# Graph attention: softmax denominators from a ones column in V, in-place exponentials in `prob`, and repacked SBUF scratch and weight staging

A Trainium2 kernel in raw Bass, reviewed for correctness before it was run.

## The reference

~~~python
import numpy as np
import jax
import jax.numpy as jnp
def _softmax(x, axis=-1):
    return jax.nn.softmax(x, axis=axis)
def _gelu(x):
    return jax.nn.gelu(x, approximate=True)
def _silu(x):
    return jax.nn.silu(x)
def _sigmoid(x):
    return jax.nn.sigmoid(x)
def _layernorm(x, axis=-1, eps=1e-05):
    m = jnp.mean(x, axis=axis, keepdims=True)
    v = jnp.var(x, axis=axis, keepdims=True)
    return (x - m) / jnp.sqrt(v + eps)
def _scatter_add(tgt, idx, src, axis=0):
    return tgt.at[idx].add(src)
def _segment_sum(src, seg, n):
    return jax.ops.segment_sum(src, seg, n)
kernel_name = 'mk_adj_resnorm_d2_adj_r2_614392'
def setup_inputs(seed: int=0):
    np.random.seed(seed)
    _w = jnp.asarray
    def _rec_inputs():
        import jax
        import jax.numpy as jnp
        _gk = jax.random.key(seed)
        x = -0.0001538 + 1 * jax.random.normal(jax.random.fold_in(_gk, 1), (32, 256, 384), jnp.float32)
        _w = (1.0 + jnp.arange(256, dtype=jnp.float32)) ** (-0.5)
        _w = _w / _w.mean()
        _pij = jnp.clip(0.0625 * _w[:, None] * _w[None, :], 0.0, 1.0)
        _a = jax.random.uniform(jax.random.fold_in(_gk, 2), (32, 256, 256)) < _pij
        _af = _a.astype(jnp.float32)
        adj = _af
        return (x, adj)
    x, adj = _rec_inputs()
    def _L0_gnn_setup():
        import jax, jax.numpy as jnp
        import numpy as np
        LN_EPS = 1e-12
        def _digcn_forward(hidden_state, adjacency_matrix, Wl, bl, Ws, bs, Wr, br, ln_w, ln_b):
            B, S, D = hidden_state.shape
            temper = jnp.asarray(D, jnp.float32) ** 0.5
            i = jnp.arange(S)
            upper = (i[None, :] > i[:, None]).astype(hidden_state.dtype)
            lower = (i[None, :] < i[:, None]).astype(hidden_state.dtype)
            def layer(h, params):
                wl, b_l, ws, b_s, wr, b_r, g, beta = params
                u = jnp.einsum('bid,bjd->bij', h, h) / temper
                a = jax.nn.softmax(u, axis=-1)
                delta = a * adjacency_matrix
                attn = delta / (jnp.sum(delta, axis=-1, keepdims=True) + 1e-10)
                hl = h @ wl.T + b_l
                hs = h @ ws.T + b_s
                hr = h @ wr.T + b_r
                diag_a = jnp.diagonal(attn, axis1=1, axis2=2)
                ctx = jnp.einsum('bij,bjd->bid', attn * upper, hl) + diag_a[..., None] * hs + jnp.einsum('bij,bjd->bid', attn * lower, hr)
                mean = ctx.mean(-1, keepdims=True)
                var = ctx.var(-1, keepdims=True)
                o = (ctx - mean) / jnp.sqrt(var + LN_EPS) * g + beta
                return (jax.nn.relu(o), None)
            out, _ = jax.lax.scan(layer, hidden_state, (Wl, bl, Ws, bs, Wr, br, ln_w, ln_b))
            return out
        key = jax.random.key(seed)
        ks = jax.random.split(key, 6)
        B, S, D, L = (8, 512, 384, 2)
        scale = (1.0 / D) ** 0.5
        hidden_state = jax.random.normal(ks[0], (B, S, D), jnp.float32)
        adjacency_matrix = (jax.random.uniform(ks[1], (B, S, S)) < 0.05).astype(jnp.float32)
        Wl = jax.random.normal(ks[2], (L, D, D), jnp.float32) * scale
        Ws = jax.random.normal(ks[3], (L, D, D), jnp.float32) * scale
        Wr = jax.random.normal(ks[4], (L, D, D), jnp.float32) * scale
        bl = jnp.zeros((L, D), jnp.float32)
        bs = jnp.zeros((L, D), jnp.float32)
        br = jnp.zeros((L, D), jnp.float32)
        ln_w = jnp.ones((L, D), jnp.float32)
        ln_b = jnp.zeros((L, D), jnp.float32)
        return dict(hidden_state=hidden_state, adjacency_matrix=adjacency_matrix, Wl=Wl, bl=bl, Ws=Ws, bs=bs, Wr=Wr, br=br, ln_w=ln_w, ln_b=ln_b)
    _L0_gnn_all = _L0_gnn_setup()
    _L0_gnn_in = {k: v for k, v in _L0_gnn_all.items() if k in ('Wl', 'bl', 'Ws', 'bs', 'Wr', 'br', 'ln_w', 'ln_b')}
    del _L0_gnn_all
    def _L1_gnn_setup():
        import jax, jax.numpy as jnp
        import numpy as np
        B, N, D, H = (8, 512, 384, 12)
        HD = D // H
        def _split_heads(x):
            b, n, _ = x.shape
            return x.reshape(b, n, H, HD).transpose(0, 2, 1, 3)
        key = jax.random.key(seed)
        ks = jax.random.split(key, 10)
        input_graph = jax.random.normal(ks[0], (B, N, D), dtype=jnp.float32)
        u = jax.random.uniform(ks[1], (B, N, N), dtype=jnp.float32)
        keep = jax.random.uniform(ks[2], (B, N, N)) < 0.15
        adj = jnp.where(keep, u, 0.0)
        s = 1.0 / np.sqrt(D)
        Wq = jax.random.normal(ks[3], (D, D), dtype=jnp.float32) * s
        bq = jnp.zeros((D,), dtype=jnp.float32)
        Wk = jax.random.normal(ks[4], (D, D), dtype=jnp.float32) * s
        bk = jnp.zeros((D,), dtype=jnp.float32)
        Wv = jax.random.normal(ks[5], (D, D), dtype=jnp.float32) * s
        bv = jnp.zeros((D,), dtype=jnp.float32)
        beta = jnp.asarray(0.1, dtype=jnp.float32)
        return {'input_graph': input_graph, 'adj': adj, 'Wq': Wq, 'bq': bq, 'Wk': Wk, 'bk': bk, 'Wv': Wv, 'bv': bv, 'beta': beta}
    _L1_gnn_all = _L1_gnn_setup()
    _L1_gnn_in = {k: v for k, v in _L1_gnn_all.items() if k in ('Wq', 'bq', 'Wk', 'bk', 'Wv', 'bv', 'beta')}
    del _L1_gnn_all
    return {'x': x, 'adj': adj, 'L0_gnn_Wl': _L0_gnn_in['Wl'], 'L0_gnn_bl': _L0_gnn_in['bl'], 'L0_gnn_Ws': _L0_gnn_in['Ws'], 'L0_gnn_bs': _L0_gnn_in['bs'], 'L0_gnn_Wr': _L0_gnn_in['Wr'], 'L0_gnn_br': _L0_gnn_in['br'], 'L0_gnn_ln_w': _L0_gnn_in['ln_w'], 'L0_gnn_ln_b': _L0_gnn_in['ln_b'], 'L1_gnn_Wq': _L1_gnn_in['Wq'], 'L1_gnn_bq': _L1_gnn_in['bq'], 'L1_gnn_Wk': _L1_gnn_in['Wk'], 'L1_gnn_bk': _L1_gnn_in['bk'], 'L1_gnn_Wv': _L1_gnn_in['Wv'], 'L1_gnn_bv': _L1_gnn_in['bv'], 'L1_gnn_beta': _L1_gnn_in['beta']}
def reference(x, adj, L0_gnn_Wl, L0_gnn_bl, L0_gnn_Ws, L0_gnn_bs, L0_gnn_Wr, L0_gnn_br, L0_gnn_ln_w, L0_gnn_ln_b, L1_gnn_Wq, L1_gnn_bq, L1_gnn_Wk, L1_gnn_bk, L1_gnn_Wv, L1_gnn_bv, L1_gnn_beta):
    import jax
    import jax.numpy as jnp
    def _L0_gnn_ref(hidden_state, adjacency_matrix, Wl, bl, Ws, bs, Wr, br, ln_w, ln_b):
        import jax, jax.numpy as jnp
        import numpy as np
        LN_EPS = 1e-12
        def _digcn_forward(hidden_state, adjacency_matrix, Wl, bl, Ws, bs, Wr, br, ln_w, ln_b):
            B, S, D = hidden_state.shape
            temper = jnp.asarray(D, jnp.float32) ** 0.5
            i = jnp.arange(S)
            upper = (i[None, :] > i[:, None]).astype(hidden_state.dtype)
            lower = (i[None, :] < i[:, None]).astype(hidden_state.dtype)
            def layer(h, params):
                wl, b_l, ws, b_s, wr, b_r, g, beta = params
                u = jnp.einsum('bid,bjd->bij', h, h) / temper
                a = jax.nn.softmax(u, axis=-1)
                delta = a * adjacency_matrix
                attn = delta / (jnp.sum(delta, axis=-1, keepdims=True) + 1e-10)
                hl = h @ wl.T + b_l
                hs = h @ ws.T + b_s
                hr = h @ wr.T + b_r
                diag_a = jnp.diagonal(attn, axis1=1, axis2=2)
                ctx = jnp.einsum('bij,bjd->bid', attn * upper, hl) + diag_a[..., None] * hs + jnp.einsum('bij,bjd->bid', attn * lower, hr)
                mean = ctx.mean(-1, keepdims=True)
                var = ctx.var(-1, keepdims=True)
                o = (ctx - mean) / jnp.sqrt(var + LN_EPS) * g + beta
                return (jax.nn.relu(o), None)
            out, _ = jax.lax.scan(layer, hidden_state, (Wl, bl, Ws, bs, Wr, br, ln_w, ln_b))
            return out
        return _digcn_forward(hidden_state, adjacency_matrix, Wl, bl, Ws, bs, Wr, br, ln_w, ln_b)
    def _L1_gnn_ref(input_graph, adj, Wq, bq, Wk, bk, Wv, bv, beta):
        import jax, jax.numpy as jnp
        import numpy as np
        B, N, D, H = (8, 512, 384, 12)
        HD = D // H
        def _split_heads(x):
            b, n, _ = x.shape
            return x.reshape(b, n, H, HD).transpose(0, 2, 1, 3)
        q = _split_heads(input_graph @ Wq + bq)
        k = _split_heads(input_graph @ Wk + bk)
        v = _split_heads(input_graph @ Wv + bv)
        scores = jnp.einsum('bhqd,bhkd->bhqk', q, k) / jnp.sqrt(jnp.asarray(HD, input_graph.dtype))
        adj_e = adj[:, None, :, :]
        scores = scores + beta * adj_e
        scores = jnp.where(adj_e > 0, scores, jnp.asarray(-9000000000000000.0, scores.dtype))
        probs = jax.nn.softmax(scores, axis=-1)
        out = jnp.einsum('bhqk,bhkd->bhqd', probs, v)
        return out.transpose(0, 2, 1, 3).reshape(input_graph.shape[0], input_graph.shape[1], D)
    x = _layernorm(x + _L0_gnn_ref(x, adj, L0_gnn_Wl, L0_gnn_bl, L0_gnn_Ws, L0_gnn_bs, L0_gnn_Wr, L0_gnn_br, L0_gnn_ln_w, L0_gnn_ln_b), axis=-1)
    x = _layernorm(x + _L1_gnn_ref(x, adj, L1_gnn_Wq, L1_gnn_bq, L1_gnn_Wk, L1_gnn_bk, L1_gnn_Wv, L1_gnn_bv, L1_gnn_beta), axis=-1)
    return x
_drawn_inputs = setup_inputs
def setup_inputs(seed=0):
    import zlib
    import numpy as np
    out = dict(_drawn_inputs(seed))
    spreads = {'L0_gnn_bl': (0.0, 0.1),
     'L0_gnn_bs': (0.0, 0.1),
     'L0_gnn_br': (0.0, 0.1),
     'L0_gnn_ln_w': (1.0, 0.2),
     'L0_gnn_ln_b': (0.0, 0.1),
     'L1_gnn_bq': (0.0, 0.319),
     'L1_gnn_bk': (0.0, 0.8),
     'L1_gnn_bv': (0.0, 0.1)}
    factors = {}
    for name, (base, spread) in spreads.items():
        noise = np.random.default_rng([zlib.crc32(name.encode()), seed]).standard_normal(out[name].shape)
        drawn = base * np.exp(spread * noise) if base else spread * noise
        out[name] = jnp.asarray(drawn.astype(out[name].dtype))
    for name, factor in factors.items():
        out[name] = (out[name] * factor).astype(out[name].dtype)
    return out
~~~

## The kernel before

This version passed the check below.

Parts that the change does not touch are left out, as marked.

~~~python
from contextlib import ExitStack
import numpy as np
import concourse.bass as bass
from concourse import mybir
F32 = mybir.dt.float32
F32R = mybir.dt.float32r
BF16 = mybir.dt.bfloat16
F16 = mybir.dt.float16
ALU = mybir.AluOpType
ACT = mybir.ActivationFunctionType
AX = mybir.AxisListType
P = 128
NH = 12
VP = 3
SLOTS = 3
EPS_GRAPH = 1e-12
EPS_NORM = 1e-5
EPS_ATTN = 1e-10
MASKED = -9000000000000000.0
BIG = 3.0e38
PARTS = ((0, 0), (0, 1), (1, 0))
ORDER = {
    "pe": """
        late_weights.10 late_attend.9 late_weights.11 q.0 late_attend.10 late_attend.11 q.1 q.2 k.0 turn_h.0 k.1
        turn_h.1 k.2 v.0 turn_h.2 v.1 b_scores.0 b_proj.0 turn_x.0 b_proj.1 b_proj.2 b_turn.0 b_proj.3 b_proj.4
        scores.0 turn_x.1 turn_x.2 scores.1 weights.0 b_proj.5 scores.2 a_scores.0 b_mix.0 weights.1 scores.3
        attend.0 b_mix.1 scores.4 attend.1 weights.2 a_proj.0 scores.5 weights.3 a_proj.1 attend.2 scores.6
        a_proj.2 attend.3 a_turn.0 weights.4 scores.7 a_proj.3 weights.5 attend.4 scores.8 weights.6 attend.5
        a_proj.4 weights.7 attend.6 scores.9 a_proj.5 weights.8 turn_y.0 scores.10 attend.7 a_mix.0 weights.9
        attend.8 scores.11 turn_y.1 a_mix.1 turn_y.2""",
# ... lines 31 to 49 left out
STAGE_D = ("late_weights", "late_attend", "c_sum", "c_stat", "c_norm", "c_apply", "c_store")
STAGE_C = ("q", "k", "v", "scores", "weights", "attend")
# ... lines 52 to 64 left out
def graph_attention_kernel(nc, x, adj, wl, ws, wr, bl, bs, br, ln_w, ln_b,
                           wq, wk, wv, bq, bk, bv, beta, out):
    NB, S, D = x.shape
    NT = S // P
    NC = D // P
    HD = D // NH
    HPG = P // HD
    LAYERS = wl.shape[0]
    TEMPER = float(D) ** -0.5
    SCALE = float(HD) ** -0.5
# ... lines 75 to 78 left out
    with ExitStack() as ctx:
        def sb(name, shape, dt=F32):
            return ctx.enter_context(nc.sbuf_tensor(name, shape, dt))
        def bank(name):
            return ctx.enter_context(nc.psum_tensor(name, [P, 512], F32))
        def sem(name):
            return ctx.enter_context(nc.semaphore(name))
# ... lines 86 to 105 left out
        attT = [sb(f"attT{p}", [P, NT, S], F32R) for p in "hl"]
        up = [sb(f"up{p}", [P, NT, P], F32R) for p in "hl"]
        low = [sb(f"low{p}", [P, NT, P], F32R) for p in "hl"]
        hlr = [sb(f"hlr{p}", [P, NT, 2, D], F32R) for p in "hl"]
        self_part = sb("self_part", [P, NT, D])
        mixed = sb("mixed", [P, NT, D])
        normed = sb("normed", [P, NT, D])
        diag_tmp = sb("diag_tmp", [P, NT, P], BF16)
        y_in = sb("y_in", [P, NT, D])
        res = sb("res", [P, NT, D])
        bias_adj = sb("bias_adj", [P, NT, S])
        qk_hi = sb("qk_hi", [P, 2, NC, S], F32R)
        qk_lo = sb("qk_lo", [P, 2, NC, S], F32R)
        q_st = sb("q_st", [P, NH, S], F32R)
        k_st = sb("k_st", [P, NH, S], F32R)
        v_parts = sb("v_parts", [P, NT, NH, VP, HD], BF16)
        v_rest = sb("v_rest", [P, NT, D])
        neg_adj = v_rest[:, :, 0:S]
        masked = sb("masked", [P, NT, S])
        prob = sb("prob", [P, 2, NT, S])
        pT_hi = sb("pT_hi", [P, 2, NT, S], F16)
        pT_lo = sb("pT_lo", [P, 2, NT, S], F16)
        result = sb("result", [P, NT, D])
        att = result[:, :, :].rearrange("p i (h d) -> p i h d", h=NH)
        negmax = sb("negmax", [P, NT])
        ubias = sb("ubias", [P, NT])
        zsum = sb("zsum", [P, NT])
        ssum = sb("ssum", [P, NT])
        diag = sb("diag", [P, NT])
        inv_s = {k: sb(f"inv_s_{k}", [P, NT]) for k in "ab"}
        hmin = sb("hmin", [P, NT, NH])
        hsum = sb("hsum", [P, NT, NH])
        hinv = sb("hinv", [P, NT, NH])
        norms = ("a", "b", "y", "c")
        stats = {k: sb(f"stats_{k}", [P, NT, 6]) for k in norms}
        mv = {k: sb(f"mv_{k}", [P, NT, 2]) for k in norms}
        var = {k: sb(f"var_{k}", [P, NT]) for k in "ab"}
        var.update({k: mv[k][:, :, 1] for k in "yc"})
        eps = {"a": EPS_GRAPH, "b": EPS_GRAPH, "y": EPS_NORM, "c": EPS_NORM}
        shift = sb("shift", [P, NT])
        inv_s2 = {k: sb(f"inv_s2_{k}", [P, NT]) for k in "ab"}
        eps_col = {EPS_GRAPH: sb("eps_graph", [P, 1]), EPS_NORM: sb("eps_norm", [P, 1])}
        lnv = {k: sb(f"lnv_{k}", [P, NT]) for k in norms}
        y0 = {k: sb(f"y0_{k}", [P, NT]) for k in norms}
        tmp = {k: sb(f"tmp_{k}", [P, NT]) for k in norms}
        rstd = {k: sb(f"rstd_{k}", [P, NT]) for k in norms}
        def flat(ap):
            return ap.rearrange("p i j -> p (i j)")[:, 0:D]
        staging = [flat(prob[:, 0, :, :]), flat(prob[:, 1, :, :]), flat(bias_adj[:, :, :])]
        staging += [y_in[:, i, :] for i in range(NT)] + [flat(masked[:, :, :])]
        staging += [buf[:, i, :] for buf in (res, result, v_rest) for i in range(NT)]
        BATCH = 3 * NC
        bank_w = [bank("bank_w0"), bank("bank_w1")]
        bank_u = bank("bank_u")
        bank_t = bank("bank_t")
        bank_m = bank("bank_m")
        bank_s = bank("bank_s")
        bank_p = bank("bank_p")
        bank_o = bank("bank_o")
        s_setup = sem("s_setup")
        s_const = sem("s_const")
        s_stage = [sem(f"s_stage{n}") for n in range(3)]
        s_w_hi, s_split = sem("s_w_hi"), sem("s_split")
        s_pool_c = sem("s_pool_c")
        s_xa, s_xb = sem("s_xa"), sem("s_xb")
# ... lines 171 to 200 left out
        STACKED = 16 * SLOTS * HPG
# ... lines 202 to 223 left out
        def _(sp):
            def stack(c, which):
# ... lines 226 to 228 left out
                for slot in range(SLOTS):
                    part = (qk_hi, (qk_lo, qk_hi)[side], (qk_hi, qk_lo)[side])[slot]
                    for r in range(HPG):
                        sp.dma_start((q_st, k_st)[side][slot * HD:(slot + 1) * HD, r::HPG, :].bitcast(F32),
                                     part[r * HD:(r + 1) * HD, side, :, :].bitcast(F32)).then_inc(s_stack[which], 16)
            def body(t, todo):
                names = [n for n, _ in todo]
# ... lines 236 to 270 left out
            def load(n):
                mats = [w[n] for w in (wl, ws, wr)] if n < LAYERS else (wq, wk, wv)
                for k in range(BATCH):
                    q = BATCH * n + k
                    wait(sp, s_split, q - len(staging) + 1)
                    sp.dma_start(staging[q % len(staging)], mats[k // NC][k % NC * P:(k % NC + 1) * P, :]
                                 ).then_inc(s_stage[n], 16)
# ... lines 278 to 284 left out
        def _(pe):
            def mm(dst, lhsT, rhs, start, stop):
                return nc.tensor.matmul(dst, lhsT, rhs, start=start, stop=stop)
            def turn_x(t, k):
# ... lines 289 to 291 left out
                for i in range(NT):
                    last = nc.tensor.transpose(bank_t[:, i * P:(i + 1) * P], x_in[:, i, k * P:(k + 1) * P], ident[:, :])
                last.then_inc(s_tx_pe, 1)
            def turn_h(t, k):
                pe.wait_ge(s_h1, NT * t)
# ... lines 297 to 300 left out
                for i in range(NT):
                    last = nc.tensor.transpose(bank_t[:, i * P:(i + 1) * P], normed[:, i, k * P:(k + 1) * P], ident[:, :])
                last.then_inc(s_th_pe, 1)
            def turn_y(t, k):
                pe.wait_ge(s_y, NT * t)
# ... lines 306 to 310 left out
                for i in range(NT):
                    last = nc.tensor.transpose(bank_t[:, i * P:(i + 1) * P], y_in[:, i, k * P:(k + 1) * P], ident[:, :])
                last.then_inc(s_ty_pe, 1)
            def graph_scores(n, hT, ready):
                ready()
                wait(pe, s_at_lo, n)
                for i in range(NT):
                    for c in range(NC):
                        for a, b in PARTS:
                            last = mm(bank_u[:, i * S:(i + 1) * S], hT[a][:, c, i * P:(i + 1) * P], hT[b][:, c, :],
                                      c == 0 and (a, b) == PARTS[0], c == NC - 1 and (a, b) == PARTS[-1])
                last.then_inc(s_u, 1)
            def a_scores(t, _k):
                graph_scores(layer_a(t), hT_ac, lambda: pe.wait_ge(s_tx_lo, NC * (t + 1)))
            def b_scores(t, _k):
                graph_scores(layer_b(t), hT_b, lambda: pe.wait_ge(s_th_lo, NC * t))
            def projection(n, layer, hT, j):
# ... lines 328 to 332 left out
                for c in range(NC):
                    for a, b in PARTS:
                        mm(bank_w[i][:, 0:D], hT[a][:, c, i * P:(i + 1) * P], w_graph[layer][b][:, c, m, :],
                           c == 0 and (a, b) == PARTS[0], False)
                mm(bank_w[i][:, 0:D], pick_bias[layer][:, :], bias_rows[:, m, :], False, True).then_inc(s_proj, 1)
            def a_proj(t, j):
                if j < 2:
# ... lines 340 to 343 left out
            def b_proj(t, j):
                if j < 2:
                    wait(pe, s_proj_rd, 4 * layer_b(t) - 1 + j)
                    wait(pe, s_v_rd, NT * (t - 1) - 1 + j)
                if j == 0:
                    pe.wait_ge(s_th_lo, NC * t)
                projection(layer_b(t), 1, hT_b, j)
            def graph_turn(n):
                pe.wait_ge(s_em, 2 * (n + 1))
                for j in range(NT):
                    for i in range(NT):
                        last = nc.tensor.transpose(bank_u[:, j * S + i * P:j * S + (i + 1) * P],
                                                   expu[:, i, j * P:(j + 1) * P], ident[:, :])
                last.then_inc(s_at, 1)
            def mix(n, i):
                pe.wait_ge(s_cut, n + 1)
# ... lines 360 to 364 left out
                for src, jb, ib, j, side in terms:
                    for a, b in PARTS:
                        w = src[a][:, jb, :] if ib is None else src[a][:, jb, ib * P:(ib + 1) * P]
                        last = mm(bank_m[:, 0:D], w, hlr[b][:, j, side, :], count == 0, count == 8)
                        count += 1
                last.then_inc(s_mix, 1)
            def qk(t, side, g):
                s, j = t - 2, NC * side + g
# ... lines 373 to 379 left out
                for c in range(NC):
                    for a, b in PARTS:
                        last = mm(bank_w[j % 2][:, 0:S], w_qkv[a][:, c, side, g * P:(g + 1) * P], hT_ac[b][:, c, :],
                                  c == 0 and (a, b) == PARTS[0], c == NC - 1 and (a, b) == PARTS[-1])
                last.then_inc(s_qk, 1)
            def v(t, i):
                s = t - 2
                pe.wait_ge(s_qk_lo, 6 * s + 5 + i)
                for c in range(NC):
                    for a, b in PARTS:
                        last = mm(bank_w[i][:, 0:D], hT_ac[a][:, c, i * P:(i + 1) * P], w_qkv[b][:, c, 2, :],
                                  c == 0 and (a, b) == PARTS[0], c == NC - 1 and (a, b) == PARTS[-1])
                last.then_inc(s_v, 1)
            def scores(t, h):
                s = t - 2
# ... lines 395 to 398 left out
                for i in range(NT):
                    last = mm(bank_s[:, i * S:(i + 1) * S], q_st[0:SLOTS * HD, h, i * P:(i + 1) * P],
                              k_st[0:SLOTS * HD, h, :], True, True)
                last.then_inc(s_sc, 1)
            def weights(t, h):
                s = t - 2
                pe.wait_ge(s_prob, NT * (NH * s + h + 1))
                wait(pe, s_pt_lo, NH * s + h)
                for j in range(NT):
                    for i in range(NT):
                        last = nc.tensor.transpose(bank_p[:, j * S + i * P:j * S + (i + 1) * P],
                                                   prob[:, h % 2, i, j * P:(j + 1) * P], ident[:, :])
                last.then_inc(s_pt, 1)
            def attend(t, h):
                s = t - 2
                pe.wait_ge(s_pt_lo, NH * s + h + 1)
                if h == 0:
                    pe.wait_ge(s_v_all, NT * (s + 1))
                if h % 2 == 0:
                    wait(pe, s_att, NH // 2 * s + h // 2)
                for i in range(NT):
                    at = (2 * i + h % 2) * VP * HD
                    for j in range(NT):
                        vp = v_parts[:, j, h, :, :].rearrange("p a d -> p (a d)")
                        mm(bank_o[:, at:at + VP * HD], pT_hi[:, h % 2, j, i * P:(i + 1) * P], vp, j == 0, False)
                        last = mm(bank_o[:, at:at + 2 * HD], pT_lo[:, h % 2, j, i * P:(i + 1) * P], vp[:, 0:2 * HD],
                                  False, j == NT - 1)
                last.then_inc(s_pv, 1)
            steps = {
                "split": lambda t, n: pe.wait_ge(s_setup, n + 1),
                "turn_x": turn_x, "turn_h": turn_h, "turn_y": turn_y,
                "a_scores": a_scores, "b_scores": b_scores, "a_proj": a_proj, "b_proj": b_proj,
                "a_turn": lambda t, k: graph_turn(layer_a(t)), "b_turn": lambda t, k: graph_turn(layer_b(t)),
                "a_mix": lambda t, k: mix(layer_a(t), k), "b_mix": lambda t, k: mix(layer_b(t), k),
                "q": lambda t, k: qk(t, 0, k), "k": lambda t, k: qk(t, 1, k), "v": v, "scores": scores, "weights": weights, "late_weights": lambda t, k: weights(t - 1, k), "attend": attend,
                "late_attend": lambda t, k: attend(t - 1, k),
            }
            pe.wait_ge(s_pool_c, 6)
            pipeline(pe, "pe", lambda t, todo: run(steps, todo, t))
        @block.scalar
        def _(act):
# ... lines 440 to 465 left out
            def turn_h(t, k):
                act.wait_ge(s_th_pe, NC * (t - 1) + k + 1)
                f = mixed[:, 0, 0:S] if k == 0 else (mixed[:, 1, 0:S] if k == 1 else self_part[:, 0, 0:S])
                for dst in (f, hT_b[0][:, k, :]):
                    nc.scalar.activation(dst, bank_t[:, 0:S], ACT.Relu, bias=b1_col[:, k:k + 1],
                                         scale=g1_col[:, k:k + 1]).then_inc(s_th_f, 1)
            def graph_exp(n):
                act.wait_ge(s_ub, n + 1)
                wait(act, s_at, n)
                for i in range(NT):
                    nc.scalar.activation(expu[:, i, :], bank_u[:, i * S:(i + 1) * S], ACT.Exp, bias=ubias[:, i:i + 1],
                                         scale=TEMPER, accum_out=zsum[:, i:i + 1]).then_inc(s_exp, 1)
            def proj_hi(n, j):
                m, i = j // 2, j % 2
                act.wait_ge(s_proj, 6 * n + j + 1)
                if m == 1:
                    act.wait_ge(s_diag, NT * (n + 1))
                    wait(act, s_mix_rd, 2 * n)
                    nc.scalar.activation(self_part[:, i, :], bank_w[i][:, 0:D], ACT.Copy,
                                         scale=diag[:, i:i + 1]).then_inc(s_self, 1)
                else:
                    if j == 0:
                        wait(act, s_mix, 2 * n)
                    nc.scalar.activation(hlr[0][:, i, m // 2, :], bank_w[i][:, 0:D], ACT.Copy).then_inc(s_proj_hi, 1)
            def graph_turn(n):
                act.wait_ge(s_at, n + 1)
# ... lines 492 to 494 left out
            def root(k, index):
                act.wait_ge(s_var[k], (index + 1) * (NT if k in "yc" else 1))
                nc.scalar.activation(lnv[k][:, :], var[k] if k in "yc" else var[k][:, :], ACT.Ln,
                                     bias=eps_col[eps[k]][:, :]).then_inc(s_ln[k], 1)
                act.wait_ge(s_ln[k], index + 1)
                nc.scalar.activation(y0[k][:, :], lnv[k][:, :], ACT.Exp, scale=-0.5).then_inc(s_y0[k], 1)
            def b_apply(t, _k):
                act.wait_ge(s_shift, t)
                for i in range(NT):
                    nc.scalar.activation(normed[:, i, :], mixed[:, i, :], ACT.Identity, bias=shift[:, i:i + 1],
                                         scale=rstd["b"][:, i:i + 1]).then_inc(s_scaled, 1)
            def c_norm(t, _k):
                root("c", t - 3)
            def c_store(t, _k):
                act.wait_ge(s_out_ok, (t - 2) * NT)
                act.dma_start(out_v[t - 3], result[:, :, :]).then_inc(s_out, 16)
            def qk(t, side, g):
                s, j = t - 2, NC * side + g
                act.wait_ge(s_qk, 6 * s + j + 1)
                wait(act, s_stack["qk"[side]], STACKED * s)
                nc.scalar.activation(qk_hi[:, side, g, :], bank_w[j % 2][:, 0:S], ACT.Identity,
                                     bias=(q_bias, k_bias)[side][:, g:g + 1]).then_inc(s_qk_hi, 1)
            def v(t, i):
                s = t - 2
                act.wait_ge(s_v, NT * s + i + 1)
                if i == 0:
                    wait(act, s_pv, NH * s)
                nc.scalar.activation(v_parts[:, i, :, 0, :], bank_w[i][:, 0:D].rearrange("p (h d) -> p h d", h=NH),
                                     ACT.Copy).then_inc(s_v_hi, 1)
            def scores(t, h):
                s = t - 2
                wait(act, s_pt, NH * s + max(h - 1, 0))
                for i in range(NT):
                    act.wait_ge(s_msk, NT * (NH * s + h) + i + 1)
                    nc.scalar.activation(prob[:, h % 2, i, :], masked[:, i, :], ACT.Exp, bias=hmin[:, i, h:h + 1],
                                         scale=-1.0, accum_out=hsum[:, i, h:h + 1]).then_inc(s_prob, 1)
            def weights(t, h):
                s = t - 2
                act.wait_ge(s_pt, NH * s + h + 1)
                wait(act, s_pv, NH * s + max(h - 1, 0))
                nc.scalar.activation(pT_hi[:, h % 2, :, :].rearrange("p j i -> p (j i)"), bank_p[:, :], ACT.Copy).then_inc(s_pt_hi, 1)
            steps = {
                "split": split, "turn_x": turn_x, "turn_h": turn_h, "turn_y": turn_y,
                "a_scores": lambda t, k: graph_exp(layer_a(t)), "b_scores": lambda t, k: graph_exp(layer_b(t)),
                "a_proj": lambda t, k: proj_hi(layer_a(t), k), "b_proj": lambda t, k: proj_hi(layer_b(t), k),
                "a_turn": lambda t, k: graph_turn(layer_a(t)), "b_turn": lambda t, k: graph_turn(layer_b(t)),
                "h_norm": lambda t, k: root("a", t - 1), "b_norm": lambda t, k: root("b", t - 1),
                "b_norm2": lambda t, k: root("y", t - 1), "b_apply": b_apply, "c_norm": c_norm, "c_store": c_store,
                "q": lambda t, k: qk(t, 0, k), "k": lambda t, k: qk(t, 1, k), "v": v, "scores": scores, "weights": weights, "late_weights": lambda t, k: weights(t - 1, k),
            }
            pipeline(act, "act", lambda t, todo: run(steps, todo, t))
        @block.vector
        def _(dve):
# ... lines 548 to 557 left out
            def constants():
                dve.wait_ge(s_pool_c, 6)
                for e, col in eps_col.items():
                    link(ve.memset(col[:, :], e))
# ... lines 562 to 571 left out
            def split(_t, n):
# ... lines 573 to 575 left out
                for k in range(BATCH):
                    dve.wait_ge(s_w_hi, BATCH * n + k + 1)
                    ve.tensor_tensor(w[1][:, k % NC, k // NC, :], staging[(BATCH * n + k) % len(staging)],
                                     w[0][:, k % NC, k // NC, :], ALU.subtract).then_inc(s_split, 1)
                dve.wait_ge(s_split, BATCH * (n + 1))
                dve.sem_inc(s_setup, 1)
            def turn_x(t, k):
                dve.wait_ge(s_tx_hi, NC * t + k + 1)
                ve.tensor_tensor(hT_ac[1][:, k, :], bank_t[:, 0:S], hT_ac[0][:, k, :], ALU.subtract).then_inc(s_tx_lo, 1)
            def turn_y(t, k):
                dve.wait_ge(s_ty_hi, NC * (t - 1) + k + 1)
                ve.tensor_tensor(hT_ac[1][:, k, :], bank_t[:, 0:S], hT_ac[0][:, k, :], ALU.subtract).then_inc(s_ty_lo, 1)
            def turn_h(t, k):
                dve.wait_ge(s_th_f, 2 * (NC * (t - 1) + k + 1))
                f = mixed[:, 0, 0:S] if k == 0 else (mixed[:, 1, 0:S] if k == 1 else self_part[:, 0, 0:S])
                ve.tensor_tensor(hT_b[1][:, k, :], f, hT_b[0][:, k, :], ALU.subtract).then_inc(s_th_lo, 1)
            def graph_scores(n):
                dve.wait_ge(s_u, n + 1)
                link(ve.tensor_reduce(negmax[:, :], bank_u[:, :].rearrange("p (i j) -> p i j", i=NT), AX.X, ALU.max, negate=True))
                ve.tensor_scalar(ubias[:, :], negmax[:, :], TEMPER, None, ALU.mult).then_inc(s_ub, 1)
            def graph_mask(n, k, count):
                wait(dve, s_self, 2 * n)
                dve.wait_ge(s_adj[k], count)
                for i in range(NT):
                    dve.wait_ge(s_exp, 2 * n + i + 1)
                    ve.scalar_tensor_tensor(expu[:, i, :], expu[:, i, :], 1.0, adj_in[:, i, :], ALU.mult, ALU.mult,
                                            accum_out=ssum[:, i:i + 1]).then_inc(s_em, 1)
                dve.wait_ge(s_em, 2 * (n + 1))
                mark(ve.scalar_tensor_tensor(inv_s[k][:, :], zsum[:, :], EPS_ATTN, ssum[:, :], ALU.mult, ALU.add))
                for i in range(NT):
                    ve.scalar_tensor_tensor(diag_tmp[:, i, :], expu[:, i, i * P:(i + 1) * P], 1.0, ident[:, :],
                                            ALU.mult, ALU.mult, accum_out=diag[:, i:i + 1]).then_inc(s_diag, 1)
                settle()
                link(ve.reciprocal(inv_s[k][:, :], inv_s[k][:, :]))
                mark(ve.tensor_tensor(inv_s2[k][:, :], inv_s[k][:, :], inv_s[k][:, :], ALU.mult))
            def projection(n, j):
                m, i = j // 2, j % 2
                if m != 1:
                    dve.wait_ge(s_proj_hi, 4 * n + (j if m == 0 else j - 2) + 1)
                    ve.tensor_tensor(hlr[1][:, i, m // 2, :], bank_w[i][:, 0:D], hlr[0][:, i, m // 2, :],
                                     ALU.subtract).then_inc(s_proj_rd, 1)
            def graph_turn(n):
                dve.wait_ge(s_at_hi, n + 1)
                ve.tensor_tensor(attT[1][:, :, :].rearrange("p j i -> p (j i)"), bank_u[:, :],
                                 attT[0][:, :, :].rearrange("p j i -> p (j i)"), ALU.subtract).then_inc(s_at_lo, 1)
            def mix(n, i, k):
                dve.wait_ge(s_mix, 2 * n + i + 1)
                dve.wait_ge(s_self, 2 * (n + 1))
                ve.tensor_tensor(mixed[:, i, :], bank_m[:, 0:D], self_part[:, i, :], ALU.add).then_inc(s_mix_rd, 1)
                dve.wait_ge(s_mix_rd, 2 * n + i + 1)
                mark(ve.bn_stats(stats[k][:, i, :], mixed[:, i, :]))
# ... lines 627 to 636 left out
            def graph_norm(k):
# ... lines 638 to 641 left out
                settle()
                ve.tensor_tensor(var[k][:, :], mv[k][:, :, 1], inv_s2[k][:, :], ALU.mult).then_inc(s_var[k], 1)
            def h_apply(t, _k):
                refine("a", t - 1, inv_s["a"][:, :])
                for i in range(NT):
                    ve.tensor_scalar(normed[:, i, :], mixed[:, i, :], mv["a"][:, i, 0:1], rstd["a"][:, i:i + 1],
                                     ALU.subtract, ALU.mult).then_inc(s_h1, 1)
            def b_apply(t, _k):
                refine("b", t - 1, inv_s["b"][:, :])
                ve.scalar_tensor_tensor(shift[:, :], mv["b"][:, :, 0], -1.0, rstd["b"][:, :], ALU.mult, ALU.mult
                                        ).then_inc(s_shift, 1)
            def b_resid(t, i):
# ... lines 654 to 656 left out
                ve.scalar_tensor_tensor(normed[:, i, :], normed[:, i, :], 0.0, x_in[:, i, :],
                                        ALU.max, ALU.add).then_inc(s_resid, 1)
                dve.wait_ge(s_resid, NT * (t - 1) + i + 1)
                mark(ve.bn_stats(stats["y"][:, i, :], normed[:, i, :]))
# ... lines 661 to 665 left out
            def b_out(t, _k):
# ... lines 667 to 669 left out
                for i in range(NT):
                    ve.tensor_scalar(y_in[:, i, :], normed[:, i, :], mv["y"][:, i, 0:1], rstd["y"][:, i:i + 1],
                                     ALU.subtract, ALU.mult).then_inc(s_y, 1)
            def qk(t, side, g):
                s, j = t - 2, NC * side + g
                dve.wait_ge(s_qk_hi, 6 * s + j + 1)
                ve.scalar_tensor_tensor(qk_lo[:, side, g, :], bank_w[j % 2][:, 0:S],
                                        (q_bias, k_bias)[side][:, g:g + 1], qk_hi[:, side, g, :],
                                        ALU.add, ALU.subtract).then_inc(s_qk_lo, 1)
            def v(t, i):
                s = t - 2
                dve.wait_ge(s_v_hi, NT * s + i + 1)
                if i == 0:
                    dve.wait_ge(s_badj, s + 1)
                ve.tensor_tensor(v_rest[:, i, :].rearrange("p (h d) -> p h d", h=NH),
                                 bank_w[i][:, 0:D].rearrange("p (h d) -> p h d", h=NH),
                                 v_parts[:, i, :, 0, :], ALU.subtract).then_inc(s_v_rd, 1)
            def scores(t, h):
                s = t - 2
                dve.wait_ge(s_sc, NH * s + h + 1)
                if h == 0:
                    dve.wait_ge(s_badj, s + 1)
                wait(dve, s_prob, NT * (NH * s + h))
                apart(dve)
                for i in range(NT):
                    ve.tensor_tensor_reduce(masked[:, i, :], bank_s[:, i * S:(i + 1) * S], bias_adj[:, i, :],
                                            -SCALE, BIG, ALU.add, ALU.min, hmin[:, i, h:h + 1]).then_inc(s_msk, 1)
            def weights(t, h):
                s = t - 2
                dve.wait_ge(s_pt_hi, NH * s + h + 1)
                ve.tensor_tensor(pT_lo[:, h % 2, :, :].rearrange("p j i -> p (j i)"), bank_p[:, :],
                                 pT_hi[:, h % 2, :, :].rearrange("p j i -> p (j i)"), ALU.subtract).then_inc(s_pt_lo, 1)
            def attend(t, h):
                if h % 2 == 1:
                    s = t - 2
                    if h == 1:
                        wait(dve, s_out, 16 * s)
                    dve.wait_ge(s_pv, NH * s + h + 1)
                    ve.tensor_reduce(att[:, :, h - 1:h + 1, :],
                                     bank_o[:, 0:NT * 2 * VP * HD].rearrange("p (i h a d) -> p i h d a", i=NT, h=2, a=VP),
                                     AX.X, ALU.add).then_inc(s_att, 1)
            def c_sum(t, _k):
                s = t - 3
                dve.wait_ge(s_prob, NT * NH * (s + 1))
                ve.reciprocal(hinv[:, :, :], hsum[:, :, :]).then_inc(s_hinv, 1)
            def c_stat(t, i):
                dve.wait_ge(s_csum, NT * (t - 3) + i + 1)
                mark(ve.bn_stats(stats["c"][:, i, :], result[:, i, :]))
            def c_norm(t, _k):
                settle()
                apart(dve)
                for i in range(NT):
                    ve.bn_aggr(mv["c"][:, i, :], stats["c"][:, i, :]).then_inc(s_var["c"], 1)
            def c_apply(t, _k):
                refine("c", t - 3)
                for i in range(NT):
                    ve.tensor_scalar(result[:, i, :], result[:, i, :], mv["c"][:, i, 0:1], rstd["c"][:, i:i + 1],
                                     ALU.subtract, ALU.mult).then_inc(s_out_ok, 1)
            def a_mask(t, _k):
                graph_mask(layer_a(t), "a", 16 * (t + 1))
# ... lines 730 to 744 left out
            PER_ITERATION = 34
# ... lines 746 to 757 left out
            pipeline(dve, "dve", body)
        @block.gpsimd
        def _(pool):
            gp = nc.gpsimd
            gp.memset(bias_rows[:, :, :].bitcast(F32), 0.0).then_inc(s_pool_c, 1)
            gp.memset(ident[:, :], 1.0).then_inc(s_pool_c, 1)
            gp.memset(mask_up[:, :], 1.0).then_inc(s_pool_c, 1)
            pool.wait_ge(s_pool_c, 3)
            gp.affine_select(out=ident[:, :], in_=ident[:, :], pattern=[[-1, P]], compare_op=ALU.is_equal, fill=0.0,
                             base=0, channel_multiplier=1).then_inc(s_pool_c, 1)
            gp.affine_select(out=mask_low[:, :], in_=mask_up[:, :], pattern=[[1, P]], compare_op=ALU.is_gt, fill=0.0,
                             base=0, channel_multiplier=-1).then_inc(s_pool_c, 1)
            pool.wait_ge(s_pool_c, 5)
            gp.affine_select(out=mask_up[:, :], in_=mask_up[:, :], pattern=[[-1, P]], compare_op=ALU.is_gt, fill=0.0,
                             base=0, channel_multiplier=1).then_inc(s_pool_c, 1)
            pool.wait_ge(s_pool_c, 6)
            pool.wait_ge(s_setup, 1)
            def graph_turn(n):
                pool.wait_ge(s_at_lo, n + 1)
                wait(pool, s_mix, 2 * n)
                for part in range(2):
                    blocks = attT[part][:, :, :].rearrange("p j (i q) -> p (j i) q", i=NT)[:, 0::3, :]
                    for dst, keep in ((up, mask_up), (low, mask_low)):
                        ins = gp.tensor_tensor(dst[part][:, :, :], blocks,
                                               keep[:, :].unsqueeze(1).to_broadcast([P, NT, P]), ALU.mult)
                ins.then_inc(s_cut, 1)
            def q(t, g):
                s = t - 2
                if g == 0:
                    pool.wait_ge(s_adj["c"], 16 * (s + 1))
                    wait(pool, s_msk, NT * NH * s)
                    wait(pool, s_v_all, NT * s)
                    apart(pool)
                    gp.tensor_scalar(neg_adj[:, :, :], adj_in[:, :, :], 0.0, MASKED / SCALE, ALU.is_le, ALU.mult
                                     ).then_inc(s_pool, 1)
                    gp.tensor_scalar(bias_adj[:, :, :], adj_in[:, :, :], 0.0, beta_col[:, 0:1], ALU.max, ALU.mult
                                     ).then_inc(s_pool, 1)
                    pool.wait_ge(s_pool, 2 * (s + 1))
                    gp.tensor_tensor(bias_adj[:, :, :], bias_adj[:, :, :], neg_adj[:, :, :], ALU.add).then_inc(s_badj, 1)
                if g == 2:
                    pool.wait_ge(s_y, NT * (s + 1))
                    wait(pool, s_csum, NT * s)
                    gp.tensor_tensor(res[:, :, :], y_in[:, :, :], v_bias[:, :].unsqueeze(1).to_broadcast([P, NT, D]),
                                     ALU.add).then_inc(s_res, 1)
            def b_apply(t, _k):
                s = t - 1
                for i in range(NT):
                    pool.wait_ge(s_scaled, NT * s + i + 1)
                    gp.tensor_tensor(normed[:, i, :], normed[:, i, :], g2_row[:, :], ALU.mult).then_inc(s_affine_mid, 1)
                for i in range(NT):
                    pool.wait_ge(s_affine_mid, NT * s + i + 1)
                    gp.tensor_tensor(normed[:, i, :], normed[:, i, :], b2_row[:, :], ALU.add).then_inc(s_affine, 1)
            def c_sum(t, _k):
                s = t - 3
                pool.wait_ge(s_hinv, s + 1)
                pool.wait_ge(s_att, NH // 2 * (s + 1))
                for i in range(NT):
                    gp.tensor_tensor(att[:, i, :, :], att[:, i, :, :],
                                     hinv[:, i, :].unsqueeze(2).to_broadcast([P, NH, HD]), ALU.mult).then_inc(s_csum_mid, 1)
                for i in range(NT):
                    pool.wait_ge(s_csum_mid, NT * s + i + 1)
                    gp.tensor_tensor(result[:, i, :], result[:, i, :], res[:, i, :], ALU.add).then_inc(s_csum, 1)
            def v(t, i):
                s = t - 2
                pool.wait_ge(s_v_rd, NT * s + i + 1)
                wait(pool, s_pv, NH * s)
                apart(pool)
                rest = v_rest[:, i, :].rearrange("p (h d) -> p h d", h=NH)
                gp.tensor_copy(v_parts[:, i, :, 1, :], rest).then_inc(s_v_mid, 1)
                pool.wait_ge(s_v_mid, NT * s + i + 1)
                gp.tensor_tensor(v_parts[:, i, :, 2, :], rest, v_parts[:, i, :, 1, :], ALU.subtract).then_inc(s_v_all, 1)
            steps = {
                "a_turn": lambda t, k: graph_turn(layer_a(t)), "b_turn": lambda t, k: graph_turn(layer_b(t)),
                "q": q, "v": v, "b_apply": b_apply, "c_sum": c_sum,
                "split": lambda t, n: pool.wait_ge(s_setup, n + 1),
            }
            pipeline(pool, "pool", lambda t, todo: run(steps, todo, t))
_WEIGHTS_T = ("L0_gnn_Wl", "L0_gnn_Ws", "L0_gnn_Wr")
_INS = ["x", "adj", "L0_gnn_Wl", "L0_gnn_Ws", "L0_gnn_Wr", "L0_gnn_bl", "L0_gnn_bs", "L0_gnn_br",
        "L0_gnn_ln_w", "L0_gnn_ln_b", "L1_gnn_Wq", "L1_gnn_Wk", "L1_gnn_Wv", "L1_gnn_bq", "L1_gnn_bk",
        "L1_gnn_bv", "L1_gnn_beta"]
def kernel(**inputs):
    import concourse.bacc as _bacc
    from concourse.bass_utils import run_bass_kernel_spmd as _run
    nc = _bacc.Bacc("TRN2", target_bir_lowering=False, num_devices=1)
    arrays, args = {}, []
    for name in _INS:
# ... lines 845 to 851 left out
        args.append(nc.dram_tensor(f"in_{name}", a.shape, mybir.dt.from_np(a.dtype), kind="ExternalInput").ap())
    shape = arrays["in_x"].shape
    args.append(nc.dram_tensor("out_0", shape, F32, kind="ExternalOutput").ap())
# ... lines 855 to 858 left out
~~~

## The change

The softmax row sums of the second layer now come out of the `attend` matmuls: each head of V gains a 33rd column that is one in the first part and zero in the others, so `att[:, :, :, HD]` holds the denominator and the `accum_out` of the exponential goes away. The scores are written by VectorE straight into `prob` and exponentiated in place, which removes the `masked` buffer. A separate `att` buffer keeps head outputs out of `result`, so the attend reductions wait on the scaling step and no longer on the output store. Small per-row scalars are packed into `pairs`, and the staging slot that used `masked` moves to half of `mixed`, to make room.

~~~diff
--- before.py
+++ after.py
@@ -11,8 +11,9 @@
 AX = mybir.AxisListType
 P = 128
 NH = 12
 VP = 3
+VC = 33
 SLOTS = 3
 EPS_GRAPH = 1e-12
 EPS_NORM = 1e-5
 EPS_ATTN = 1e-10
@@ -117,43 +118,46 @@
         qk_hi = sb("qk_hi", [P, 2, NC, S], F32R)
         qk_lo = sb("qk_lo", [P, 2, NC, S], F32R)
         q_st = sb("q_st", [P, NH, S], F32R)
         k_st = sb("k_st", [P, NH, S], F32R)
-        v_parts = sb("v_parts", [P, NT, NH, VP, HD], BF16)
+        v_parts = sb("v_parts", [P, NT, NH, VP, VC], BF16)
         v_rest = sb("v_rest", [P, NT, D])
         neg_adj = v_rest[:, :, 0:S]
-        masked = sb("masked", [P, NT, S])
         prob = sb("prob", [P, 2, NT, S])
         pT_hi = sb("pT_hi", [P, 2, NT, S], F16)
         pT_lo = sb("pT_lo", [P, 2, NT, S], F16)
         result = sb("result", [P, NT, D])
-        att = result[:, :, :].rearrange("p i (h d) -> p i h d", h=NH)
-        negmax = sb("negmax", [P, NT])
-        ubias = sb("ubias", [P, NT])
-        zsum = sb("zsum", [P, NT])
-        ssum = sb("ssum", [P, NT])
-        diag = sb("diag", [P, NT])
-        inv_s = {k: sb(f"inv_s_{k}", [P, NT]) for k in "ab"}
+        res_h = result[:, :, :].rearrange("p i (h d) -> p i h d", h=NH)
+        att = sb("att", [P, NT, NH, VC])
+        pairs = sb("pairs", [P, 40, NT])
+        places = iter(range(40))
+        def pair():
+            return pairs[:, next(places), :]
+        negmax = pair()
+        ubias = pair()
+        zsum = pair()
+        ssum = pair()
+        diag = pair()
+        inv_s = {k: pair() for k in "ab"}
         hmin = sb("hmin", [P, NT, NH])
-        hsum = sb("hsum", [P, NT, NH])
         hinv = sb("hinv", [P, NT, NH])
         norms = ("a", "b", "y", "c")
         stats = {k: sb(f"stats_{k}", [P, NT, 6]) for k in norms}
         mv = {k: sb(f"mv_{k}", [P, NT, 2]) for k in norms}
-        var = {k: sb(f"var_{k}", [P, NT]) for k in "ab"}
+        var = {k: pair() for k in "ab"}
         var.update({k: mv[k][:, :, 1] for k in "yc"})
         eps = {"a": EPS_GRAPH, "b": EPS_GRAPH, "y": EPS_NORM, "c": EPS_NORM}
-        shift = sb("shift", [P, NT])
-        inv_s2 = {k: sb(f"inv_s2_{k}", [P, NT]) for k in "ab"}
+        shift = pair()
+        inv_s2 = {k: pair() for k in "ab"}
         eps_col = {EPS_GRAPH: sb("eps_graph", [P, 1]), EPS_NORM: sb("eps_norm", [P, 1])}
-        lnv = {k: sb(f"lnv_{k}", [P, NT]) for k in norms}
-        y0 = {k: sb(f"y0_{k}", [P, NT]) for k in norms}
-        tmp = {k: sb(f"tmp_{k}", [P, NT]) for k in norms}
-        rstd = {k: sb(f"rstd_{k}", [P, NT]) for k in norms}
+        lnv = {k: pair() for k in norms}
+        y0 = {k: pair() for k in norms}
+        tmp = {k: pair() for k in norms}
+        rstd = {k: pair() for k in norms}
         def flat(ap):
             return ap.rearrange("p i j -> p (i j)")[:, 0:D]
         staging = [flat(prob[:, 0, :, :]), flat(prob[:, 1, :, :]), flat(bias_adj[:, :, :])]
-        staging += [y_in[:, i, :] for i in range(NT)] + [flat(masked[:, :, :])]
+        staging += [y_in[:, i, :] for i in range(NT)] + [mixed[:, 1, :]]
         staging += [buf[:, i, :] for buf in (res, result, v_rest) for i in range(NT)]
         BATCH = 3 * NC
         bank_w = [bank("bank_w0"), bank("bank_w1")]
         bank_u = bank("bank_u")
@@ -416,13 +420,13 @@
                     pe.wait_ge(s_v_all, NT * (s + 1))
                 if h % 2 == 0:
                     wait(pe, s_att, NH // 2 * s + h // 2)
                 for i in range(NT):
-                    at = (2 * i + h % 2) * VP * HD
+                    at = (2 * i + h % 2) * VP * VC
                     for j in range(NT):
                         vp = v_parts[:, j, h, :, :].rearrange("p a d -> p (a d)")
-                        mm(bank_o[:, at:at + VP * HD], pT_hi[:, h % 2, j, i * P:(i + 1) * P], vp, j == 0, False)
-                        last = mm(bank_o[:, at:at + 2 * HD], pT_lo[:, h % 2, j, i * P:(i + 1) * P], vp[:, 0:2 * HD],
+                        mm(bank_o[:, at:at + VP * VC], pT_hi[:, h % 2, j, i * P:(i + 1) * P], vp, j == 0, False)
+                        last = mm(bank_o[:, at:at + 2 * VC], pT_lo[:, h % 2, j, i * P:(i + 1) * P], vp[:, 0:2 * VC],
                                   False, j == NT - 1)
                 last.then_inc(s_pv, 1)
             steps = {
                 "split": lambda t, n: pe.wait_ge(s_setup, n + 1),
@@ -518,17 +522,16 @@
                 s = t - 2
                 act.wait_ge(s_v, NT * s + i + 1)
                 if i == 0:
                     wait(act, s_pv, NH * s)
-                nc.scalar.activation(v_parts[:, i, :, 0, :], bank_w[i][:, 0:D].rearrange("p (h d) -> p h d", h=NH),
+                nc.scalar.activation(v_parts[:, i, :, 0, 0:HD], bank_w[i][:, 0:D].rearrange("p (h d) -> p h d", h=NH),
                                      ACT.Copy).then_inc(s_v_hi, 1)
             def scores(t, h):
                 s = t - 2
-                wait(act, s_pt, NH * s + max(h - 1, 0))
                 for i in range(NT):
                     act.wait_ge(s_msk, NT * (NH * s + h) + i + 1)
-                    nc.scalar.activation(prob[:, h % 2, i, :], masked[:, i, :], ACT.Exp, bias=hmin[:, i, h:h + 1],
-                                         scale=-1.0, accum_out=hsum[:, i, h:h + 1]).then_inc(s_prob, 1)
+                    nc.scalar.activation(prob[:, h % 2, i, :], prob[:, h % 2, i, :], ACT.Exp, bias=hmin[:, i, h:h + 1],
+                                         scale=-1.0).then_inc(s_prob, 1)
             def weights(t, h):
                 s = t - 2
                 act.wait_ge(s_pt, NH * s + h + 1)
                 wait(act, s_pv, NH * s + max(h - 1, 0))
@@ -682,18 +685,18 @@
                 if i == 0:
                     dve.wait_ge(s_badj, s + 1)
                 ve.tensor_tensor(v_rest[:, i, :].rearrange("p (h d) -> p h d", h=NH),
                                  bank_w[i][:, 0:D].rearrange("p (h d) -> p h d", h=NH),
-                                 v_parts[:, i, :, 0, :], ALU.subtract).then_inc(s_v_rd, 1)
+                                 v_parts[:, i, :, 0, 0:HD], ALU.subtract).then_inc(s_v_rd, 1)
             def scores(t, h):
                 s = t - 2
                 dve.wait_ge(s_sc, NH * s + h + 1)
                 if h == 0:
                     dve.wait_ge(s_badj, s + 1)
-                wait(dve, s_prob, NT * (NH * s + h))
+                wait(dve, s_pt, NH * s + max(h - 1, 0))
                 apart(dve)
                 for i in range(NT):
-                    ve.tensor_tensor_reduce(masked[:, i, :], bank_s[:, i * S:(i + 1) * S], bias_adj[:, i, :],
+                    ve.tensor_tensor_reduce(prob[:, h % 2, i, :], bank_s[:, i * S:(i + 1) * S], bias_adj[:, i, :],
                                             -SCALE, BIG, ALU.add, ALU.min, hmin[:, i, h:h + 1]).then_inc(s_msk, 1)
             def weights(t, h):
                 s = t - 2
                 dve.wait_ge(s_pt_hi, NH * s + h + 1)
@@ -702,17 +705,17 @@
             def attend(t, h):
                 if h % 2 == 1:
                     s = t - 2
                     if h == 1:
-                        wait(dve, s_out, 16 * s)
+                        wait(dve, s_csum_mid, NT * s)
                     dve.wait_ge(s_pv, NH * s + h + 1)
                     ve.tensor_reduce(att[:, :, h - 1:h + 1, :],
-                                     bank_o[:, 0:NT * 2 * VP * HD].rearrange("p (i h a d) -> p i h d a", i=NT, h=2, a=VP),
+                                     bank_o[:, 0:NT * 2 * VP * VC].rearrange("p (i h a d) -> p i h d a", i=NT, h=2, a=VP),
                                      AX.X, ALU.add).then_inc(s_att, 1)
             def c_sum(t, _k):
                 s = t - 3
-                dve.wait_ge(s_prob, NT * NH * (s + 1))
-                ve.reciprocal(hinv[:, :, :], hsum[:, :, :]).then_inc(s_hinv, 1)
+                dve.wait_ge(s_att, NH // 2 * (s + 1))
+                ve.reciprocal(hinv[:, :, :], att[:, :, :, HD]).then_inc(s_hinv, 1)
             def c_stat(t, i):
                 dve.wait_ge(s_csum, NT * (t - 3) + i + 1)
                 mark(ve.bn_stats(stats["c"][:, i, :], result[:, i, :]))
             def c_norm(t, _k):
@@ -769,9 +772,12 @@
                              base=0, channel_multiplier=-1).then_inc(s_pool_c, 1)
             pool.wait_ge(s_pool_c, 5)
             gp.affine_select(out=mask_up[:, :], in_=mask_up[:, :], pattern=[[-1, P]], compare_op=ALU.is_gt, fill=0.0,
                              base=0, channel_multiplier=1).then_inc(s_pool_c, 1)
-            pool.wait_ge(s_pool_c, 6)
+            gp.memset(v_parts[:, :, :, :, :], 0.0).then_inc(s_pool_c, 1)
+            pool.wait_ge(s_pool_c, 7)
+            gp.memset(v_parts[:, :, :, 0, HD:VC], 1.0).then_inc(s_pool_c, 1)
+            pool.wait_ge(s_pool_c, 8)
             pool.wait_ge(s_setup, 1)
             def graph_turn(n):
                 pool.wait_ge(s_at_lo, n + 1)
                 wait(pool, s_mix, 2 * n)
@@ -809,11 +815,11 @@
                     gp.tensor_tensor(normed[:, i, :], normed[:, i, :], b2_row[:, :], ALU.add).then_inc(s_affine, 1)
             def c_sum(t, _k):
                 s = t - 3
                 pool.wait_ge(s_hinv, s + 1)
-                pool.wait_ge(s_att, NH // 2 * (s + 1))
-                for i in range(NT):
-                    gp.tensor_tensor(att[:, i, :, :], att[:, i, :, :],
+                wait(pool, s_out, 16 * s)
+                for i in range(NT):
+                    gp.tensor_tensor(res_h[:, i, :, :], att[:, i, :, 0:HD],
                                      hinv[:, i, :].unsqueeze(2).to_broadcast([P, NH, HD]), ALU.mult).then_inc(s_csum_mid, 1)
                 for i in range(NT):
                     pool.wait_ge(s_csum_mid, NT * s + i + 1)
                     gp.tensor_tensor(result[:, i, :], result[:, i, :], res[:, i, :], ALU.add).then_inc(s_csum, 1)
@@ -822,11 +828,11 @@
                 pool.wait_ge(s_v_rd, NT * s + i + 1)
                 wait(pool, s_pv, NH * s)
                 apart(pool)
                 rest = v_rest[:, i, :].rearrange("p (h d) -> p h d", h=NH)
-                gp.tensor_copy(v_parts[:, i, :, 1, :], rest).then_inc(s_v_mid, 1)
+                gp.tensor_copy(v_parts[:, i, :, 1, 0:HD], rest).then_inc(s_v_mid, 1)
                 pool.wait_ge(s_v_mid, NT * s + i + 1)
-                gp.tensor_tensor(v_parts[:, i, :, 2, :], rest, v_parts[:, i, :, 1, :], ALU.subtract).then_inc(s_v_all, 1)
+                gp.tensor_tensor(v_parts[:, i, :, 2, 0:HD], rest, v_parts[:, i, :, 1, 0:HD], ALU.subtract).then_inc(s_v_all, 1)
             steps = {
                 "a_turn": lambda t, k: graph_turn(layer_a(t)), "b_turn": lambda t, k: graph_turn(layer_b(t)),
                 "q": q, "v": v, "b_apply": b_apply, "c_sum": c_sum,
                 "split": lambda t, n: pool.wait_ge(s_setup, n + 1),
~~~

## The check

The check is the build for the chip, then a run in the instruction-level simulator with its race detector on. The run must end, and the outputs must be finite and agree with the reference within bounds. The ways it can end:

A. it passes
B. a data race: two accesses to the same memory (SBUF, PSUM or DRAM) that nothing orders, a PSUM bank conflict among them
C. a semaphore race: a wait that different increments can meet, or an increment or clear that is not ordered with a wait and can change what the wait sees
D. deadlock or hang: instructions wait on each other for ever, whether the build finds the cycle, the simulator stops, or the run times out
E. NaN or inf turns up in an output or on the way
F. wrong values: finite, but they differ from the reference by more than the check allows
G. a read of memory that was never written or still holds another tile's data, or an access out of bounds
H. the build refuses the kernel: no space, an operand or instruction that the hardware rules do not allow, or a check of the builder such as low-precision accumulation
I. the chip stops the program with an error

## The review, before the run

Here NT=2, NC=3, NH=12, HD=32, VC=33.

**Ones column and `bank_o`.** Four groups of 3·33=99 columns start at 0, 99, 198 and 297, so 396 of the 512 fp32 in the bank are used. The reduction reads exactly those 396. The `pT_lo` product covers columns 0:66, which includes the ones column, so the denominator is Σ(hi+lo), consistent with the numerator. Each row has a maximum exponential of 1, so the reciprocal is finite. The bf16 moving operand can start 2 bytes past a word, which the Trainium skill's SBUF page allows (alignment to element size).

**Initialisation of `v_parts`.** Pool memsets to 0, waits for 7, writes the ones and waits for 8. PE and VectorE still wait for 6. Increments 6 and 7 come from one in-order engine, and `s_affine_mid` already relied on that. ScalarE's later write of part 0 is ordered after the memset through Pool's `s_cut`, then PE's `mix`, then `s_v`.

**`prob` in place.** VectorE overwrites half h%2 after `wait(dve, s_pt, NH * s + max(h - 1, 0))`, so transposes up to head h-2 are done. For h=0 and h=1 the whole previous sample is done. ScalarE follows `s_msk` and PE follows `s_prob`. The dropped ScalarE wait is implied. `hmin` is covered by the same count.

**Deadlock from that wait.** It only adds something where PE issues `weights.(h-2)` after `scores.h`, which is h=4 to 8. There `weights.(h-2)` needs `s_pt_lo` from VectorE's `weights.(h-3)`. VectorE must therefore run `weights.1` before `scores.4`, and so on up to `weights.5` before `scores.8`. The VectorE order is not shown. PE's order makes this likely but does not prove it.

**`att`, `hinv`, `result`.** `attend.1` waits for `s_csum_mid` at NT·s, so Pool has read the old `att` and `hinv`. The reciprocal waits for `s_att` at 6(s+1), and Pool follows through `s_hinv`. `result` is protected by `wait(pool, s_out, 16 * s)`. `c_sum` already had to precede `attend.1`, because the old code waited there for the store.

**`pairs`.** 28 of 40 places are taken, disjoint and 8 bytes each. The visible SBUF tensors plus plausible weights come near 208 KiB, so space is tight. `att` adds 3168 bytes, while `masked` returns 2048 and the packing some more.

**Staging slot 5, least trusted.** There are 12 slots and 27 loads. Slot 5 takes q=5 (batch 0) and q=17 (batch 1, k=8). The old `masked` was untouched until t=2. `mixed[:, 1, :]` is written at t=0 by `a_mix.1`, read by `bn_stats`, and read again by `h_apply` at t=1.

The load of q=17 waits only for `wait(sp, s_split, q - len(staging) + 1)`, that is `s_split` ≥ 6. Batch 0 meets that before `a_mix` runs. VectorE's `mix` waits for `s_mix` and `s_self`, neither of which says anything about the DMA or the split of batch 1. Only VectorE program order could help, if `split.1` stood before `a_mix.1` in trip 0.

Several things suggest otherwise. `split` is a pipeline step with its own `s_setup` count per layer, and batch n feeds stage n, which points to one split per trip. The other staging buffers (`prob`, `bias_adj`, `y_in`, `res`, `result`, `v_rest`) are all first written by compute at t=1 or later. `y_in` sits in slots 3 and 4, which batch 2 (slots 6–11 and 0–2) never uses, as if staging outlived `b_out`.

If `split.1` runs at the end of trip 0 or at trip 1, the DMA into `mixed[:, 1, :]` and the `a_mix.1` write are unordered. One of them destroys the other: either a weight block or rows 128–255 of sample 0. The detector should report this before values are compared.

Chances: A 27%, B 50%, C 2%, D 9%, E 1%, F 6%, G 1%, H 3%, I 1%.

Forecast: B

## The result

The version failed with a data race.

~~~text
RaceCondition: Single-core race (core 0)
WRITE(mixed) without proper synchronization with prior op WRITE(mixed) that updates s_stage1 to 144, but this WRITE only waited on s_stage1 >= 0. The prior op is SDMA packets on HWDGE queue of SP (qSPDynamicHW) engines 0,1,2,3,4,5,6,7,8,9,10,11,12,13,14,15 (#19 on engine 0).
Prior Instruction I-79 :  SP DMACopy wait:S[s_split]>=6 out=[dt.float32@mixed_set+384:[[768, 128], [1, 384]]] in=[dt.float32@in_L0_gnn_Wr_set+245760:[[384, 128], [1, 384]]] queue=qSPDynamicHW mode=Copy oob_is_err=True cce_op=AluOpType.bypass single_packet=False ant_dge_precooked=True  update:S[s_stage1]+=16
Current Instruction I-3916 : DVE TensorTensor wait:S[s_self]>=2 out=[dt.float32@mixed_set+384:[[768, 128], [1, 384]]] in=[dt.float32@bank_m_set:[[512, 128], [1, 384]], dt.float32@self_part_set+384:[[768, 128], [1, 384]]] op=AluOpType.add  update:S[s_mix_rd]++1
~~~

## The repair

A later version passed the same check. Against the failing version:

~~~diff
--- before.py
+++ after.py
@@ -150,19 +150,19 @@
         inv_s2 = {k: pair() for k in "ab"}
         eps_col = {EPS_GRAPH: sb("eps_graph", [P, 1]), EPS_NORM: sb("eps_norm", [P, 1])}
         lnv = {k: pair() for k in norms}
         y0 = {k: pair() for k in norms}
         tmp = {k: pair() for k in norms}
         rstd = {k: pair() for k in norms}
         def flat(ap):
             return ap.rearrange("p i j -> p (i j)")[:, 0:D]
         staging = [flat(prob[:, 0, :, :]), flat(prob[:, 1, :, :]), flat(bias_adj[:, :, :])]
-        staging += [y_in[:, i, :] for i in range(NT)] + [mixed[:, 1, :]]
+        staging += [y_in[:, i, :] for i in range(NT)] + [att[:, 0, :, :].rearrange("p h c -> p (h c)")[:, 0:D]]
         staging += [buf[:, i, :] for buf in (res, result, v_rest) for i in range(NT)]
         BATCH = 3 * NC
         bank_w = [bank("bank_w0"), bank("bank_w1")]
         bank_u = bank("bank_u")
         bank_t = bank("bank_t")
         bank_m = bank("bank_m")
         bank_s = bank("bank_s")
         bank_p = bank("bank_p")
         bank_o = bank("bank_o")
~~~

## Why

**The fault.** The change removed `masked` and gave its place in the staging list to half of `mixed`:

`staging += [y_in[:, i, :] for i in range(NT)] + [mixed[:, 1, :]]`

With NT = 2 the list has 12 slots and this is slot 5. BATCH is 9, so slot 5 receives q = 5 (batch 0) and q = 17 (batch 1, k = 8).

The tool's numbers identify that second load:
- The wait for q = 17 is `s_split` ≥ 17 − 12 + 1 = 6, as in "wait:S[s_split]>=6".
- It is the ninth load on `s_stage1`, and 9·16 = 144.
- The source offset 245760 equals 147456 + 98304, one 384×384 layer plus 256 rows. That is row block 2 of layer 1 of Wr, which is k = 8.

The other access is the addition in `mix`, which writes `mixed[:, i, :]`. Offset 384 gives i = 1. "S[s_self]>=2" is `2 * (n + 1)` with n = 0. This is the first graph layer of sample 0, handled by `a_mix.1` at t = 0, since the b steps wait for counts of the previous sample.

SP may issue the load once six splits of batch 0 are done. VectorE reaches the addition after waiting for `s_mix` and `s_self`. Neither follows from the staging DMA, so VectorE has no knowledge of `s_stage1`: "only waited on s_stage1 >= 0". A split of batch 1 earlier in VectorE's program could have ordered the two, as could one on ScalarE ahead of the activations that raise `s_self`. The message implies that neither stood there.

The old `masked` was safe because `scores` first wrote it at t = 2. `mixed` is written two trips earlier, while layer 1's weights are needed only by `b_proj`, whose first real sample is at t = 1.

**The repair.** One line moves slot 5 to `att[:, 0, :, :].rearrange("p h c -> p (h c)")[:, 0:D]`. It holds 12·33 = 396 columns, of which 384 are used.

`att` is first written by `attend.1` with s = t − 2, so at t = 2. By then batch 1 has to be split, because `b_proj` at t = 1 uses those weights. The split's reads on VectorE come before the reduction, each waits for `s_w_hi`, and the split's closing `dve.wait_ge(s_split, BATCH * (n + 1))` shows them complete before the reduction. The six reductions overwrite all twelve heads and all 33 columns, so no weight data is left behind.

This cures the fault: the two lifetimes no longer overlap. It adds no wait, and it takes no space beyond the existing `att`.

The ones column, the in-place exponential in `prob`, `pairs` and the new waits on `s_pt`, `s_csum_mid` and `s_out` are unchanged in the passing version. None of them takes part in the reported pair, although writing the scores into `prob` is what removed `masked` and so made slot 5 move.

**Not settled.** The detector named one pair. Other conflicts on `mixed[:, 1, :]`, such as the split's reads against the addition, were not reported. VectorE's order list and ScalarE's `split` are left out, so the exact place of `split.1` is inferred.

## On a chip

Yes, it would very likely do harm: if the DMA lands first, `a_mix.1` overwrites a block of layer 1's Wr before it is split, and if it lands later, before `h_apply` has read them, it overwrites rows 128–255 of sample 0's mixed values. The Trainium skill's architecture page says engines synchronise only through semaphores, and none orders this pair. That the split comes after the addition is inferred from the tool message, and no chip run is shown.

## The review in hindsight

The review was right in both letter and cause. It worked out that slot 5 takes q = 17, that the load waits only for `s_split` ≥ 6, and that `a_mix.1` writes the same bytes at t = 0. All three reappear in the tool message.

The deciding step was comparing first writers: "The old `masked` was untouched until t=2", whereas `mixed[:, 1, :]` is written at t = 0. It then checked that `mix` waits for `s_mix` and `s_self`, "neither of which says anything about the DMA or the split of batch 1".

It left the position of `split.1` open, as it had to with VectorE's order list left out. It could have narrowed this further. `projection(layer_b(t), 1, hT_b, j)` first needs the batch 1 weights at t = 1, so nothing in the data flow forces `split.1` ahead of `a_mix.1`.

Its line "Only VectorE program order could help" was too narrow, because a ScalarE split of batch 1 ahead of its `s_self` increments would also have ordered the DMA before the addition. Its list of uses of `mixed[:, 1, :]` is also incomplete. ScalarE's and VectorE's `turn_h` use `mixed[:, 1, 0:S]` for k = 1, and `b_mix` writes it as well. Neither affects the forecast, because `a_mix.1` comes first.

## What to carry to other kernels

When a buffer that doubles as staging is removed and another takes its place, compare the first trip in which each is written by its main use, because the old one's late first write may have been the only protection. For each staging slot, list every load that lands in it and the wait before that load, then look for a semaphore chain from every reader of the load to the first compute write. If there is none, look for an existing buffer whose first write already depends on the staged data being consumed, as `att` does here, and check its other accesses, any initialisation included, against the loads.
